# A change to a kernel

A Trainium2 kernel in raw Bass for eight cores. Each change is traced through the code before it is run; then its result is given, and at the end why.

## The inputs

From the reference program:

~~~python
kernel_name = 'mk_conv_preact_d1_conv_nchw128_79d41f'
_drawn_inputs = setup_inputs
def setup_inputs(seed: int = 0):
    np.random.seed(seed)
    _w = jnp.asarray
    def _rec_inputs():
        import jax
        import jax.numpy as jnp
        _gk = jax.random.key(seed)
        x = -8.268e-05 + 0.9999 * jax.random.normal(jax.random.fold_in(_gk, 1), (8, 128, 224, 224), jnp.float32)
        return x
    x = _rec_inputs()
    def _L0_conv_setup():
        import jax, jax.numpy as jnp
        import numpy as np
        WS = 7
        NUM_HEADS = 4
        key = jax.random.key(seed)
        k1, k2, k3 = jax.random.split(key, 3)
        B, C, H, W = (8, 128, 224, 224)
        x = jax.random.normal(k1, (B, C, H, W), dtype=jnp.float32)
        w_qkv = jax.random.normal(k2, (3 * C, C), dtype=jnp.float32) * C ** (-0.5)
        w_proj = jax.random.normal(k3, (C, C), dtype=jnp.float32) * C ** (-0.5)
        return {'x': x, 'w_qkv': w_qkv, 'w_proj': w_proj}
    _L0_conv_all = _L0_conv_setup()
    _L0_conv_in = {k: v for k, v in _L0_conv_all.items() if k in ('w_qkv', 'w_proj', )}
    del _L0_conv_all
    return {
        "x": x,
        "L0_conv_w_qkv": _L0_conv_in["w_qkv"],
        "L0_conv_w_proj": _L0_conv_in["w_proj"],
    }
def setup_inputs(seed=0):
    import zlib
    import numpy as np
    out = dict(_drawn_inputs(seed))
    spreads = {}
    factors = {}
    for name, (base, spread) in spreads.items():
        noise = np.random.default_rng([zlib.crc32(name.encode()), seed]).standard_normal(out[name].shape)
        drawn = base * np.exp(spread * noise) if base else spread * noise
        out[name] = jnp.asarray(drawn.astype(out[name].dtype))
    for name, factor in factors.items():
        out[name] = (out[name] * factor).astype(out[name].dtype)
    return out
~~~

## The kernel

This version passes the check below.

~~~python
import concourse.bass as bass
from concourse import mybir
from contextlib import ExitStack
FP32 = mybir.dt.float32
FP32R = mybir.dt.float32r
ALU = mybir.AluOpType
ACT = mybir.ActivationFunctionType
AX = mybir.AxisListType
WS = 7
N = WS * WS
NH = 4
GROUPS = 32
EPS = 1e-5
def window_attention_groupnorm_kernel(nc, x, w_qkv_t, w_proj_t, group_mean, out):
    P, PIXELS = x.shape
    C = P
    HD = C // NH
    SCALE = HD ** -0.5
    OCT = 8
    TOK = OCT * N
    UNIT = 2 * OCT
    UTOK = UNIT * N
    NUNIT = PIXELS // UTOK
    PAIRS = UNIT // 2
    PN = PAIRS * N
    HALF = P // 2
    UPS = 2
    STRIP = UPS * UTOK
    STRIPS = PIXELS // STRIP
    SLOTS = STRIPS // 2
    PIECES = STRIP // TOK
    COUNTS = PIXELS // TOK
    SLACK = HALF - N + 1
    BANK = 512
    RING = 2
    EXPS = 4
    assert NUNIT * UTOK == PIXELS and STRIPS * STRIP == PIXELS and STRIPS == 2 * SLOTS
    EARLY = 20
    EARLY_SHARE, LATE_SHARE = EARLY / STRIPS, (STRIPS - EARLY) / STRIPS
    WARM_COUNT, WARM_MEAN, WARM_COEF = 8, 1, 2
    LATE_STEPS = 4
    BETWEEN, VAR, DEV, GROUP_STEPS = 2, 3, 4, 6
    COEF_STEPS = 2
    PADS = 14
    LEAD = 2
    TAIL = NUNIT - 4
    LEAD_P = (LEAD + 2, LEAD + 5)
    VALUES_FROM, ATTEND_FROM = 1, 2
    ctx = ExitStack()
    with ctx:
        def sb(name, shape, dtype=FP32):
            return ctx.enter_context(nc.sbuf_tensor(name, shape, dtype))
        def pb(name, shape):
            return ctx.enter_context(nc.psum_tensor(name, shape, FP32))
        def sem(name):
            return ctx.enter_context(nc.semaphore(name))
        w_qkv = sb("w_qkv", [P, 3 * C])
        w_proj = sb("w_proj", [P, C])
        w_high = sb("w_high", [P, 2, C], FP32R)
        w_low = sb("w_low", [P, 2, C], FP32R)
        bias = sb("bias", [P, 2])
        group = sb("group", [P, P])
        bn = sb("bn", [P, COUNTS, 6])
        mv_early = sb("mv_early", [P, 2])
        mv_share = sb("mv_share", [P, 2])
        mv_late = sb("mv_late", [P, 2])
        mv = sb("mv", [P, 2])
        apart = sb("apart", [P, 1])
        between = sb("between", [P, 1])
        var = sb("var", [P, 1])
        minus_mean = sb("minus_mean", [P, 1])
        dev = sb("dev", [P, 1])
        spread = sb("spread", [P, 1])
        gvar = sb("gvar", [P, 1])
        minus_half = sb("minus_half", [P, 1])
        coef = sb("coef", [P, 2])
        pixels = sb("pixels", [P, SLOTS, STRIP])
        xn = sb("xn", [P, 2, UNIT, HALF])
        xn_high = sb("xn_high", [P, 2, UTOK], FP32R)
        xn_low = sb("xn_low", [P, 2, UTOK], FP32R)
        keys = sb("keys", [P, 2, UTOK + SLACK])
        queries = sb("queries", [P, 2, UTOK])
        values = sb("values", [P, RING, PAIRS, C])
        expd = sb("expd", [P, EXPS, NH, PN])
        att = sb("att", [P, RING, NH, PN])
        smax = sb("smax", [P, PN])
        half = sb("half", [P, 2, PN])
        den = sb("den", [P, 2, PN])
        rden = sb("rden", [P, 2, PN])
        att_out = sb("att_out", [P, 2, PAIRS, 2, N])
        ps_s = pb("ps_scores", [P, NH, BANK])
        ps_o = pb("ps_out", [P, 2, BANK])
        ps_even = pb("ps_even", [P, BANK])
        ps_odd = pb("ps_odd", [P, BANK])
        GCOL = BANK - 1
        s_w = sem("weights_loaded")
        s_pad = sem("pads_set")
        s_x = [sem(f"strip_loaded{i}") for i in range(SLOTS)]
        s_piece = [sem(f"last_counted_octet_loaded{i}") for i in range(PIECES)]
        s_st = [sem(f"strip_stored{i}") for i in range(SLOTS)]
        s_bn = sem("strip_counted")
        s_early = sem("early_stats_steps_done")
        s_gm = sem("group_mean_in_psum")
        s_c = sem("group_steps_done")
        s_gv = sem("group_var_in_psum")
        s_cp = sem("coef_steps_done")
        s_wh = sem("weights_high_ready")
        s_bias_ps = sem("bias_in_psum")
        s_bias = sem("bias_copied")
        s_last = sem("odd_late_attention_ready")
        s_tail = sem("late_octet_residual_added")
        s_xh = sem("unit_high_ready")
        s_k_ps = sem("octet_k_in_psum")
        s_q_ps = sem("octet_q_in_psum")
        s_v_ps = sem("octet_v_in_psum")
        s_s = sem("scores_in_psum")
        s_max = sem("max_ready")
        s_sub = sem("max_subtracted")
        s_e = sem("exp_ready")
        s_half = sem("half_sums_ready")
        s_den = sem("denominator_ready")
        s_r = sem("reciprocal_ready")
        s_o_ps = sem("attended_in_psum")
        s_p = [sem(f"octet{o}_projected") for o in range(2)]
        s_low = sem("unit_low_ready")
        s_xn = sem("unit_normalised")
        s_k_copied = [sem(f"octet{o}_k_copied") for o in range(2)]
        s_q_copied = [sem(f"octet{o}_q_copied") for o in range(2)]
        s_v_copied = [sem(f"octet{o}_v_copied") for o in range(2)]
        s_free = sem("scores_used")
        s_att = sem("attention_ready")
        s_o = sem("attended_copied")
        s_res = sem("octet_residual_added")
        s_warm = sem("strips_counted_so_far")
        s_mean = sem("channel_mean_ready")
        s_spread = sem("spread_ready")
        s_shift = sem("shift_ready")
        s_wl = sem("weights_low_ready")
        def need(eng, semaphore, value):
            if value > 0:
                eng.wait_ge(semaphore, value)
        def plain(ap):
            return ap.bitcast(FP32)
        def octet_pixels(g):
            return pixels[:, g // PIECES % SLOTS, g % PIECES * TOK:(g % PIECES + 1) * TOK]
        def unit_pixels(u):
            return pixels[:, u // UPS % SLOTS, u % UPS * UTOK:(u % UPS + 1) * UTOK]
        def by_window(ap):
            return ap.rearrange("p (w n) -> p w n", n=N)
        def unit_tokens(u):
            return xn[:, u % 2, :, 0:N]
        counted = list(range(SLOTS, STRIPS)) + list(range(SLOTS))
        def loads_before(s):
            return (2 if s < SLOTS else 3) - (s % SLOTS == counted[-1])
        def attended_banks(u):
            return ps_o if u < TAIL else ps_s[:, 2:4, :] if u % 2 else ps_s[:, 0:2, :]
        def projected_banks(u):
            return ps_s[:, 0:2, :] if u >= TAIL and u % 2 == 0 else ps_o
        def steps(stages, end=NUNIT):
            offsets = [offset for _, offset in stages]
            for t in range(-max(offsets), end):
                for stage, offset in stages:
                    if 0 <= t + offset < NUNIT:
                        stage(t + offset)
        block = ctx.enter_context(nc.Block())
        @block.sync
        def _(sp):
            def load(s):
                sp.dma_start(pixels[:, s % SLOTS, :],
                             x[:, s * STRIP:(s + 1) * STRIP]).then_inc(s_x[s % SLOTS], 16)
            for n, s in enumerate(counted[:-1]):
                need(sp, s_bn, n - SLOTS + 1)
                load(s)
                if n == 1:
                    sp.dma_start(w_qkv[:, :], w_qkv_t).then_inc(s_w, 16)
                    sp.dma_start(w_proj[:, :], w_proj_t).then_inc(s_w, 16)
                    sp.dma_start(group[:, :], group_mean).then_inc(s_w, 16)
            sp.wait_ge(s_bn, SLOTS)
            for o in range(PIECES):
                g = counted[-1] * PIECES + o
                sp.dma_start(octet_pixels(g), x[:, g * TOK:(g + 1) * TOK]).then_inc(s_piece[o], 16)
            sp.wait_ge(s_bn, STRIPS - 4).then_inc(s_warm, 1)
            sp.wait_ge(s_bn, STRIPS).then_inc(s_warm, 1)
            for s in range(STRIPS - UPS):
                if (s + 1) * UPS < TAIL:
                    sp.wait_ge(s_o_ps, LEAD + (s + 1) * UPS + 1)
                else:
                    sp.wait_ge(s_tail, 2)
                sp.dma_start(out[:, s * STRIP:(s + 1) * STRIP],
                             pixels[:, s % SLOTS, :]).then_inc(s_st[s % SLOTS], 16)
                if 0 < s <= SLOTS:
                    sp.wait_ge(s_st[s - 1], 16)
                    load(s - 1 + SLOTS)
            for u in range(TAIL, NUNIT):
                for o in range(2):
                    sp.wait_ge(s_tail, 2 * (u - TAIL + 1) + o + 1)
                    sp.dma_start(out[:, (2 * u + o) * TOK:(2 * u + o + 1) * TOK],
                                 octet_pixels(2 * u + o)).then_inc(s_st[u // UPS % SLOTS], 16)
            for slot in range(SLOTS):
                sp.wait_ge(s_st[slot], 16 * (1 + (2 * UPS if slot >= TAIL // UPS % SLOTS else 1)))
        @block.gpsimd
        def _(pool):
            pool.memset(xn[:, :, :, :], 0.0).then_inc(s_pad, 1)
            pool.memset(plain(xn_high[:, :, :]), 0.0).then_inc(s_pad, 1)
            pool.memset(plain(xn_low[:, :, :]), 0.0).then_inc(s_pad, 1)
            pool.memset(keys[:, :, :], 0.0).then_inc(s_pad, 1)
            pool.memset(queries[:, :, :], 0.0).then_inc(s_pad, 1)
            pool.memset(values[:, :, :, :], 0.0).then_inc(s_pad, 1)
            pool.memset(att[:, :, :, :], 0.0).then_inc(s_pad, 1)
            pool.memset(att_out[:, :, :, :, :], 0.0).then_inc(s_pad, 1)
            pool.memset(plain(w_high[:, :, :]), 0.0).then_inc(s_pad, 1)
            pool.memset(plain(w_low[:, :, :]), 0.0).then_inc(s_pad, 1)
            pool.memset(mv[:, :], 0.0).then_inc(s_pad, 1)
            pool.memset(spread[:, :], 0.0).then_inc(s_pad, 1)
            pool.memset(coef[:, :], 0.0).then_inc(s_pad, 1)
            pool.memset(minus_half[:, :], -0.5).then_inc(s_pad, 1)
            pool.wait_ge(s_pad, PADS)
            def low_part(u):
                pool.wait_ge(s_xh, u + 1)
                pool.tensor_tensor(xn_low[:, u % RING, :], unit_pixels(u), plain(xn_high[:, u % RING, :]),
                                   ALU.subtract).then_inc(s_low, 1)
            for u in range(RING):
                low_part(u)
            pool.wait_ge(s_bias_ps, 1)
            pool.wait_ge(s_c, GROUP_STEPS)
            pool.tensor_tensor(coef[:, 0:1], gvar[:, :], minus_half[:, :], ALU.pow).then_inc(s_cp, 1)
            pool.wait_ge(s_cp, 1)
            pool.tensor_tensor(coef[:, 1:2], minus_mean[:, :], coef[:, 0:1],
                               ALU.mult).then_inc(s_cp, 1)
            pool.wait_ge(s_cp, COEF_STEPS).then_inc(s_shift, 1)
            def sum_halves(u):
                a = expd[:, u % EXPS, :, :]
                pool.wait_ge(s_e, u + 1)
                need(pool, s_den, u)
                pool.tensor_tensor(half[:, :, :], a[:, 0:2, :], a[:, 2:4, :],
                                   ALU.add).then_inc(s_half, 1)
            def sum_heads(u):
                pool.wait_ge(s_half, u + 1)
                need(pool, s_r, u - 1)
                pool.tensor_tensor(den[:, u % 2, :], half[:, 0, :], half[:, 1, :],
                                   ALU.add).then_inc(s_den, 1)
            def normalise_attention(u):
                pool.wait_ge(s_r, u + 1)
                pool.wait_ge(s_o_ps, LEAD + u - RING + 1)
                pool.tensor_tensor(att[:, u % RING, :, :], expd[:, u % EXPS, :, :],
                                   rden[:, u % 2, :].unsqueeze(1).broadcast_to([P, NH, PN]),
                                   ALU.mult).then_inc(s_last if u == TAIL + 1 else s_att, 1)
            def next_low_part(u):
                if u >= RING:
                    low_part(u)
            steps([(sum_halves, -2), (sum_heads, -2), (next_low_part, 1), (normalise_attention, -3)])
            normalise_attention(NUNIT - 3)
            sum_halves(NUNIT - 2)
            sum_heads(NUNIT - 2)
            sum_halves(NUNIT - 1)
            sum_heads(NUNIT - 1)
            normalise_attention(NUNIT - 2)
        @block.scalar
        def _(act):
            def loaded(u):
                s = u // UPS
                act.wait_ge(s_x[s % SLOTS], 16 * loads_before(s))
            def high_part(u):
                loaded(u)
                act.wait_ge(s_k_ps, 2 * (LEAD + u - RING + 1))
                act.activation(xn_high[:, u % RING, :], unit_pixels(u), ACT.Copy).then_inc(s_xh, 1)
            for u in range(RING):
                high_part(u)
            act.wait_ge(s_w, 48)
            act.wait_ge(s_cp, 1)
            act.activation(w_high[:, :, :].rearrange("p a c -> p (a c)"), w_qkv[:, 0:2 * C],
                           ACT.Copy, scale=coef[:, 0:1]).then_inc(s_wh, 1)
            act.wait_ge(s_cp, COEF_STEPS)
            act.wait_ge(s_bias, 1)
            def next_high_part(u):
                if u >= RING:
                    high_part(u)
            def normalise(u):
                loaded(u)
                act.wait_ge(s_v_ps, 2 * (LEAD + u - RING + 1))
                act.activation(unit_tokens(u), by_window(unit_pixels(u)), ACT.Identity,
                               scale=coef[:, 0:1], bias=coef[:, 1:2]).then_inc(s_xn, 1)
            def copy_q(u, o, ps, copied):
                act.wait_ge(s_q_ps, 2 * (LEAD + u) + o + 1)
                act.wait_ge(s_s, LEAD + u - RING + 1)
                act.activation(queries[:, u % RING, o * TOK:(o + 1) * TOK], ps[:, 0:TOK],
                               ACT.Identity, bias=bias[:, 0:1]).then_inc(copied, 1)
            def copy_k(u, o, ps, copied):
                act.wait_ge(s_k_ps, 2 * (LEAD + u) + o + 1)
                act.wait_ge(s_s, LEAD + u - RING + 1)
                act.activation(keys[:, u % RING, o * TOK:(o + 1) * TOK], ps[:, 0:TOK],
                               ACT.Identity, bias=bias[:, 1:2]).then_inc(copied, 1)
            def copy_v(u, o, ps, copied):
                act.wait_ge(s_v_ps, 2 * (LEAD + u) + o + 1)
                act.wait_ge(s_o_ps, LEAD + u - RING + 1)
                act.activation(values[:, u % RING, o * PAIRS // 2:(o + 1) * PAIRS // 2, :],
                               ps[:, :].rearrange("p (a c) -> p a c", c=C),
                               ACT.Copy).then_inc(copied, 1)
            def copy_first_k(u):
                copy_k(u, 0, ps_even, s_k_copied[0])
            def copy_first_q(u):
                copy_q(u, 0, ps_odd, s_q_copied[0])
            def copy_second_q(u):
                copy_q(u, 1, ps_even, s_q_copied[1])
            def copy_first_v(u):
                copy_v(u, 0, ps_even, s_v_copied[0])
            def copy_second_v(u):
                copy_v(u, 1, ps_odd, s_v_copied[1])
            def copy_second_k(u):
                copy_k(u, 1, ps_odd, s_k_copied[1])
            def exp(u):
                a = expd[:, u % EXPS, :, :]
                act.wait_ge(s_sub, u + 1)
                act.activation(a, a, ACT.Exp, scale=-SCALE).then_inc(s_e, 1)
            def copy_attended(u):
                act.wait_ge(s_o_ps, LEAD + u + 1)
                act.wait_ge(s_p[1], LEAD_P[1] + u - 1)
                act.activation(att_out[:, u % 2, :, :, :].rearrange("p a j n -> p j a n"),
                               attended_banks(u)[:, :, 0:PN].rearrange("p j (a n) -> p j a n", n=N),
                               ACT.Copy).then_inc(s_o, 1)
            steps([(copy_first_k, 0), (copy_first_q, 0), (copy_second_q, 0), (copy_second_k, 0),
                   (normalise, -2), (next_high_part, 2), (copy_attended, -4), (exp, -1),
                   (copy_first_v, -2), (copy_second_v, -2)], NUNIT - 1)
            copy_first_k(NUNIT - 1)
            copy_first_q(NUNIT - 1)
            copy_second_q(NUNIT - 1)
            copy_second_k(NUNIT - 1)
            normalise(NUNIT - 3)
            copy_attended(NUNIT - 5)
            exp(NUNIT - 2)
            copy_first_v(NUNIT - 3)
            normalise(NUNIT - 2)
            copy_second_v(NUNIT - 3)
            exp(NUNIT - 1)
            copy_attended(NUNIT - 4)
            normalise(NUNIT - 1)
            copy_first_v(NUNIT - 2)
            copy_second_v(NUNIT - 2)
            copy_attended(NUNIT - 3)
            copy_first_v(NUNIT - 1)
            copy_second_v(NUNIT - 1)
            copy_attended(NUNIT - 2)
            copy_attended(NUNIT - 1)
        @block.tensor
        def _(pe):
            def keep_warm(matmuls):
                for _ in range(matmuls):
                    pe.matmul(ps_odd[:, 0:TOK], queries[:, 0, 0:C], queries[:, 0, 0:TOK],
                              start=True, stop=True)
            def normalisation():
                pe.wait_ge(s_warm, 1).then_inc(s_warm, -1)
                keep_warm(WARM_COUNT)
                pe.wait_ge(s_warm, 1).then_inc(s_warm, -1)
                keep_warm(WARM_MEAN)
                pe.wait_ge(s_mean, 1).then_inc(s_mean, -1)
                pe.matmul(ps_s[:, 0, GCOL:GCOL + 1], group[:, :], mv[:, 0:1], start=True,
                          stop=True).then_inc(s_gm, 1)
                pe.wait_ge(s_spread, 1).then_inc(s_spread, -1)
                pe.matmul(ps_s[:, 0, GCOL:GCOL + 1], group[:, :], spread[:, :], start=True,
                          stop=True).then_inc(s_gv, 1)
                keep_warm(WARM_COEF)
                pe.wait_ge(s_shift, 1).then_inc(s_shift, -1)
                for w in range(2):
                    mm = pe.matmul(ps_s[:, 1, GCOL - w:GCOL - w + 1], w_qkv[:, w * C:(w + 1) * C],
                                   coef[:, 1:2], start=True, stop=True)
                mm.then_inc(s_bias_ps, 1)
                pe.wait_ge(s_wl, 1).then_inc(s_wl, -1)
            def three_passes(ps, w, u, o):
                high = xn_high[:, u % RING, o * TOK:(o + 1) * TOK]
                low = xn_low[:, u % RING, o * TOK:(o + 1) * TOK]
                pe.matmul(ps[:, 0:TOK], w_high[:, w, :], high, start=True, stop=False)
                pe.matmul(ps[:, 0:TOK], w_high[:, w, :], low, start=False, stop=False)
                return pe.matmul(ps[:, 0:TOK], w_low[:, w, :], high, start=False, stop=True)
            def project_v(u, o, ps):
                for a in range(PAIRS // 2):
                    w = o * OCT + 2 * a
                    mm = pe.matmul(ps[:, a * C:(a + 1) * C],
                                   xn[:, u % 2, w:w + 2, :].rearrange("p j n -> p (j n)"),
                                   w_qkv[:, 2 * C:3 * C], start=True, stop=True)
                return mm
            def first_k(u):
                pe.wait_ge(s_low, 1).then_inc(s_low, -1)
                pe.wait_ge(s_v_copied[0], 1).then_inc(s_v_copied[0], -1)
                three_passes(ps_even, 1, u, 0).then_inc(s_k_ps, 1)
            def first_q(u):
                pe.wait_ge(s_v_copied[1], 1).then_inc(s_v_copied[1], -1)
                three_passes(ps_odd, 0, u, 0).then_inc(s_q_ps, 1)
            def second_q(u):
                pe.wait_ge(s_k_copied[0], 1).then_inc(s_k_copied[0], -1)
                three_passes(ps_even, 0, u, 1).then_inc(s_q_ps, 1)
            def second_k(u):
                pe.wait_ge(s_q_copied[0], 1).then_inc(s_q_copied[0], -1)
                three_passes(ps_odd, 1, u, 1).then_inc(s_k_ps, 1)
            def first_v(u):
                pe.wait_ge(s_xn, 1).then_inc(s_xn, -1)
                project_v(u, 0, ps_even).then_inc(s_v_ps, 1)
            def second_v(u):
                project_v(u, 1, ps_odd).then_inc(s_v_ps, 1)
            def copied(semaphore):
                pe.wait_ge(semaphore, 1).then_inc(semaphore, -1)
            def scores(u):
                pe.wait_ge(s_q_copied[1], 1).then_inc(s_q_copied[1], -1)
                pe.wait_ge(s_k_copied[1], 1).then_inc(s_k_copied[1], -1)
                pe.wait_ge(s_free, 1).then_inc(s_free, -1)
                for a in range(PAIRS):
                    for j in range(2):
                        t = (2 * a + j) * N
                        for h in range(NH):
                            rows = slice(h * HD, (h + 1) * HD)
                            mm = pe.matmul(ps_s[j * HALF:(j + 1) * HALF, h, a * N:(a + 1) * N],
                                           keys[rows, u % RING, t:t + HALF],
                                           queries[rows, u % RING, t:t + N], start=True, stop=True)
                mm.then_inc(s_s, 1)
            def attend_in(u, banks):
                for a in range(PAIRS):
                    for j in range(2):
                        rows = slice(j * HALF, j * HALF + N)
                        for h in range(NH):
                            mm = pe.matmul(banks[h * HD:(h + 1) * HD, j, a * N:(a + 1) * N],
                                           values[rows, u % RING, a, h * HD:(h + 1) * HD],
                                           att[rows, u % RING, h, a * N:(a + 1) * N],
                                           start=True, stop=True)
                mm.then_inc(s_o_ps, 1)
            def attend(u):
                pe.wait_ge(s_att, 1).then_inc(s_att, -1)
                pe.wait_ge(s_res, 2).then_inc(s_res, -2)
                attend_in(u, ps_o)
            def project(u, o, banks=ps_o):
                tokens = att_out[:, u % RING, :, :, :].rearrange("p a j n -> p (a j n)")
                pe.matmul(banks[:, o, 0:TOK], w_proj[:, :], tokens[:, o * TOK:(o + 1) * TOK],
                          start=True, stop=True).then_inc(s_p[o], 1)
            def project_first(u):
                pe.wait_ge(s_o, 1).then_inc(s_o, -1)
                project(u, 0)
            def project_second(u):
                project(u, 1)
            def step(turn, t):
                first_k(t)
                first_q(t)
                project_second(t - 5)
                second_q(t)
                second_k(t)
                with pe.If(turn >= ATTEND_FROM):
                    attend(t - 4)
                scores(t)
                with pe.If(turn >= VALUES_FROM):
                    first_v(t - 2)
                    second_v(t - 2)
                    project_first(t - 4)
            pe.wait_ge(s_w, 48)
            pe.wait_ge(s_pad, PADS)
            def given(semaphore, count):
                pe.wait_ge(s_pad, PADS).then_inc(semaphore, count)
            given(s_low, LEAD)
            given(s_xn, LEAD)
            given(s_k_copied[0], LEAD)
            given(s_q_copied[0], LEAD)
            given(s_q_copied[1], LEAD)
            given(s_k_copied[1], LEAD)
            given(s_v_copied[0], LEAD + 3)
            given(s_v_copied[1], LEAD + 3)
            given(s_free, LEAD + 1)
            given(s_att, LEAD)
            given(s_res, 2 * (LEAD + 1))
            given(s_o, LEAD_P[0])
            given(s_warm, 2)
            given(s_mean, 1)
            given(s_spread, 1)
            given(s_shift, 1)
            given(s_wl, 1)
            with pe.Fori(0, 2) as round_:
                normalisation()
                first = ATTEND_FROM - ATTEND_FROM * round_
                with pe.Fori(first, round_ * (NUNIT // 2 - ATTEND_FROM - 1) + ATTEND_FROM + 1) as turn:
                    step(turn, 0)
                    step(turn, 1)
            def project_late(u):
                pe.wait_ge(s_o, 1).then_inc(s_o, -1)
                project(u, 0, projected_banks(u))
                project(u, 1, projected_banks(u))
            project_second(TAIL - 1)
            with pe.Fori(0, 2) as late:
                pe.wait_ge(s_att, 1).then_inc(s_att, -1)
                pe.wait_ge(s_free, 1).then_inc(s_free, -1)
                attend_in(TAIL, attended_banks(TAIL))
                with pe.If(late < 1):
                    copied(s_v_copied[0])
                    first_v(NUNIT - 2)
                    copied(s_v_copied[1])
                    second_v(NUNIT - 2)
                pe.wait_ge(s_last, 1).then_inc(s_last, -1)
                attend_in(TAIL + 1, attended_banks(TAIL + 1))
                project_late(TAIL)
                with pe.If(late < 1):
                    copied(s_v_copied[0])
                    first_v(NUNIT - 1)
                    copied(s_v_copied[1])
                    second_v(NUNIT - 1)
                pe.wait_ge(s_res, 2).then_inc(s_res, -2)
                project_late(TAIL + 1)
                with pe.If(late < 1):
                    copied(s_v_copied[0])
                    copied(s_v_copied[1])
        @block.vector
        def _(dve):
            def aggregate(to, first, last):
                return dve.bn_aggr(
                    to, bn[:, first * PIECES:last * PIECES, :].rearrange("p a t -> p (a t)"))
            for n, s in enumerate(counted):
                if n < STRIPS - 1:
                    dve.wait_ge(s_x[s % SLOTS], 16 * (n // SLOTS + 1))
                for o in range(PIECES):
                    if n == STRIPS - 1:
                        dve.wait_ge(s_piece[o], 16)
                    ins = dve.bn_stats(bn[:, n * PIECES + o, :], octet_pixels(s * PIECES + o))
                ins.then_inc(s_bn, 1)
                if n == EARLY:
                    dve.wait_ge(s_bn, EARLY)
                    aggregate(mv_early[:, :], 0, EARLY).then_inc(s_early, 1)
                    dve.wait_ge(s_early, 1)
                    dve.tensor_scalar(mv_share[:, :], mv_early[:, :], EARLY_SHARE, None,
                                      ALU.mult).then_inc(s_early, 1)
            dve.wait_ge(s_bn, STRIPS)
            aggregate(mv_late[:, :], EARLY, STRIPS).then_inc(s_early, 1)
            dve.wait_ge(s_pad, PADS)
            dve.wait_ge(s_early, 3)
            dve.wait_ge(s_gm, 1)
            dve.scalar_tensor_tensor(mv[:, 0:1], mv_late[:, 0:1], LATE_SHARE, mv_share[:, 0:1], ALU.mult,
                                     ALU.add).then_inc(s_mean, 1)
            dve.tensor_tensor(apart[:, :], mv_early[:, 0:1], mv_late[:, 0:1],
                              ALU.subtract).then_inc(s_early, 1)
            dve.scalar_tensor_tensor(mv[:, 1:2], mv_late[:, 1:2], LATE_SHARE, mv_share[:, 1:2], ALU.mult,
                                     ALU.add).then_inc(s_c, 1)
            dve.wait_ge(s_early, LATE_STEPS)
            dve.scalar_tensor_tensor(between[:, :], apart[:, :], EARLY_SHARE * LATE_SHARE, apart[:, :],
                                     ALU.mult, ALU.mult).then_inc(s_c, 1)
            dve.wait_ge(s_c, BETWEEN)
            dve.tensor_tensor(var[:, :], between[:, :], mv[:, 1:2], ALU.add).then_inc(s_c, 1)
            dve.wait_ge(s_gm, 2)
            dve.wait_ge(s_c, VAR)
            dve.tensor_tensor(dev[:, :], mv[:, 0:1], ps_s[:, 0, GCOL:GCOL + 1],
                              ALU.subtract).then_inc(s_c, 1)
            dve.wait_ge(s_c, DEV)
            dve.wait_ge(s_gv, 1)
            dve.scalar_tensor_tensor(spread[:, :], dev[:, :], dev[:, :], var[:, :], ALU.mult,
                                     ALU.add).then_inc(s_spread, 1)
            dve.tensor_tensor(minus_mean[:, :], dev[:, :], mv[:, 0:1], ALU.subtract).then_inc(s_c, 1)
            dve.wait_ge(s_gv, 2)
            dve.tensor_scalar(gvar[:, :], ps_s[:, 0, GCOL:GCOL + 1], EPS, None, ALU.add).then_inc(s_c, 1)
            dve.wait_ge(s_wh, 1)
            dve.scalar_tensor_tensor(w_low[:, :, :].rearrange("p a c -> p (a c)"), w_qkv[:, 0:2 * C],
                                     coef[:, 0:1], plain(w_high[:, :, :]).rearrange("p a c -> p (a c)"),
                                     ALU.mult, ALU.subtract).then_inc(s_wl, 1)
            dve.wait_ge(s_bias_ps, 2)
            dve.tensor_scalar(bias[:, 0:1], ps_s[:, 1, GCOL:GCOL + 1], 1.0, None, ALU.mult)
            dve.tensor_scalar(bias[:, 1:2], ps_s[:, 1, GCOL - 1:GCOL], 1.0, None,
                              ALU.mult).then_inc(s_bias, 1)
            def max_of_heads(u):
                dve.wait_ge(s_s, LEAD + u + 1)
                need(dve, s_sub, u)
                dve.tensor_reduce(smax[:, :], ps_s[:, :, 0:PN].rearrange("p h n -> p n h"), AX.X,
                                  ALU.max).then_inc(s_max, 1)
            def subtract_max(u):
                dve.wait_ge(s_max, u + 1)
                need(dve, s_den, u - EXPS + 3)
                dve.tensor_tensor(expd[:, u % EXPS, :, :],
                                  smax[:, :].unsqueeze(1).broadcast_to([P, NH, PN]),
                                  ps_s[:, :, 0:PN], ALU.subtract).then_inc(s_sub, 1)
                dve.wait_ge(s_sub, u + 1).then_inc(s_free, 1)
            def reciprocal(u):
                dve.wait_ge(s_den, u + 1)
                dve.reciprocal(rden[:, u % 2, :], den[:, u % 2, :]).then_inc(s_r, 1)
            def add_residual(u, o):
                dve.wait_ge(s_p[o], LEAD_P[o] + u + 1)
                px = unit_pixels(u)[:, o * TOK:(o + 1) * TOK]
                add = dve.tensor_tensor(px, projected_banks(u)[:, o, 0:TOK], px, ALU.add)
                add.then_inc(s_res if u < TAIL - 1 else s_tail, 1)
            def add_first_residual(u):
                add_residual(u, 0)
            def add_second_residual(u):
                add_residual(u, 1)
            def normalise_last(u):
                dve.wait_ge(s_r, u + 1)
                dve.wait_ge(s_e, u + 1)
                dve.wait_ge(s_o_ps, LEAD + u - RING + 1)
                dve.tensor_tensor(att[:, u % RING, :, :], expd[:, u % EXPS, :, :],
                                  rden[:, u % 2, :].unsqueeze(1).broadcast_to([P, NH, PN]),
                                  ALU.mult).then_inc(s_last, 1)
            steps([(add_first_residual, -5), (add_second_residual, -5), (reciprocal, -2),
                   (max_of_heads, 0), (subtract_max, 0)])
            add_first_residual(TAIL - 1)
            add_second_residual(TAIL - 1)
            dve.wait_ge(s_tail, 2).then_inc(s_res, 2)
            reciprocal(NUNIT - 2)
            reciprocal(NUNIT - 1)
            add_first_residual(TAIL)
            add_second_residual(TAIL)
            dve.wait_ge(s_tail, 4).then_inc(s_free, 1)
            normalise_last(NUNIT - 1)
            add_first_residual(TAIL + 1)
            add_second_residual(TAIL + 1)
            dve.wait_ge(s_tail, 6).then_inc(s_res, 2)
            for u in range(TAIL + 2, NUNIT):
                add_first_residual(u)
                add_second_residual(u)
def kernel(x, L0_conv_w_qkv, L0_conv_w_proj):
    import numpy as np
    import concourse.bacc as bacc
    from concourse.bass_utils import run_bass_kernel_spmd
    x = np.asarray(x)
    B, C, H, W = x.shape
    windows = x.reshape(B, C, H // WS, WS, W // WS, WS).transpose(0, 1, 2, 4, 3, 5)
    windows = np.ascontiguousarray(windows).reshape(B, C, H * W)
    size = C // GROUPS
    shared = {
        "w_qkv_t": np.ascontiguousarray(np.asarray(L0_conv_w_qkv).T),
        "w_proj_t": np.ascontiguousarray(np.asarray(L0_conv_w_proj).T),
        "group_mean": np.kron(np.eye(GROUPS, dtype=np.float32),
                              np.full((size, size), 1.0 / size, np.float32)),
    }
    maps = [{"x": windows[b], **shared} for b in range(B)]
    nc = bacc.Bacc("TRN2", target_bir_lowering=False, num_devices=B)
    args = [nc.dram_tensor(n, a.shape, FP32, kind="ExternalInput").ap() for n, a in maps[0].items()]
    out = nc.dram_tensor("out", windows.shape[1:], FP32, kind="ExternalOutput").ap()
    window_attention_groupnorm_kernel(nc, *args, out)
    r = run_bass_kernel_spmd(nc, maps, core_ids=list(range(B)))
    y = np.stack([r.results[b]["out"] for b in range(B)])
    y = y.reshape(B, C, H // WS, W // WS, WS, WS).transpose(0, 1, 2, 4, 3, 5)
    return np.ascontiguousarray(y).reshape(B, C, H, W)
~~~

## The check

Each version is built for the chip and then run in the instruction-level simulator with its race detector on. The run must end, and the outputs must be finite and agree with the reference within bounds. A version can fail by a data race, a semaphore race, a deadlock, NaN or inf, wrong values, a read of memory that it has not written, or a refusal by the build. The simulator fills memory that was never written with NaN and refuses most reads of bytes that still belong to an earlier tile.

## Change 1, to the kernel above

~~~diff
--- before.py
+++ after.py
@@ -35,13 +35,13 @@
     RING = 2
     EXPS = 4
     assert NUNIT * UTOK == PIXELS and STRIPS * STRIP == PIXELS and STRIPS == 2 * SLOTS
-    EARLY = 20
+    EARLY = 26
     EARLY_SHARE, LATE_SHARE = EARLY / STRIPS, (STRIPS - EARLY) / STRIPS
     WARM_COUNT, WARM_MEAN, WARM_COEF = 8, 1, 2
     LATE_STEPS = 4
     BETWEEN, VAR, DEV, GROUP_STEPS = 2, 3, 4, 6
     COEF_STEPS = 2
-    PADS = 14
+    PADS = 15
     LEAD = 2
     TAIL = NUNIT - 4
     LEAD_P = (LEAD + 2, LEAD + 5)
@@ -56,6 +56,8 @@
             return ctx.enter_context(nc.semaphore(name))
         w_qkv = sb("w_qkv", [P, 3 * C])
         w_proj = sb("w_proj", [P, C])
+        w_proj_high = sb("w_proj_high", [P, C], FP32R)
+        w_proj_low = sb("w_proj_low", [P, C], FP32R)
         w_high = sb("w_high", [P, 2, C], FP32R)
         w_low = sb("w_low", [P, 2, C], FP32R)
         bias = sb("bias", [P, 2])
@@ -80,6 +82,7 @@
         xn_low = sb("xn_low", [P, 2, UTOK], FP32R)
         keys = sb("keys", [P, 2, UTOK + SLACK])
         queries = sb("queries", [P, 2, UTOK])
+        att_out = queries[:, :, :].rearrange("p r (a j n) -> p r a j n", j=2, n=N)
         values = sb("values", [P, RING, PAIRS, C])
         expd = sb("expd", [P, EXPS, NH, PN])
         att = sb("att", [P, RING, NH, PN])
@@ -87,7 +90,8 @@
         half = sb("half", [P, 2, PN])
         den = sb("den", [P, 2, PN])
         rden = sb("rden", [P, 2, PN])
-        att_out = sb("att_out", [P, 2, PAIRS, 2, N])
+        att_high = sb("att_out_high", [P, 2, PAIRS, 2, N], FP32R)
+        att_low = sb("att_out_low", [P, 2, PAIRS, 2, N], FP32R)
         ps_s = pb("ps_scores", [P, NH, BANK])
         ps_o = pb("ps_out", [P, 2, BANK])
         ps_even = pb("ps_even", [P, BANK])
@@ -107,6 +111,9 @@
         s_wh = sem("weights_high_ready")
         s_bias_ps = sem("bias_in_psum")
         s_bias = sem("bias_copied")
+        s_ph = sem("output_weights_high_ready")
+        s_pl = sem("output_weights_low_ready")
+        s_oh = sem("attended_high_ready")
         s_last = sem("odd_late_attention_ready")
         s_tail = sem("late_octet_residual_added")
         s_xh = sem("unit_high_ready")
@@ -207,7 +214,8 @@
             pool.memset(queries[:, :, :], 0.0).then_inc(s_pad, 1)
             pool.memset(values[:, :, :, :], 0.0).then_inc(s_pad, 1)
             pool.memset(att[:, :, :, :], 0.0).then_inc(s_pad, 1)
-            pool.memset(att_out[:, :, :, :, :], 0.0).then_inc(s_pad, 1)
+            pool.memset(plain(att_high[:, :, :, :, :]), 0.0).then_inc(s_pad, 1)
+            pool.memset(plain(att_low[:, :, :, :, :]), 0.0).then_inc(s_pad, 1)
             pool.memset(plain(w_high[:, :, :]), 0.0).then_inc(s_pad, 1)
             pool.memset(plain(w_low[:, :, :]), 0.0).then_inc(s_pad, 1)
             pool.memset(mv[:, :], 0.0).then_inc(s_pad, 1)
@@ -215,6 +223,9 @@
             pool.memset(coef[:, :], 0.0).then_inc(s_pad, 1)
             pool.memset(minus_half[:, :], -0.5).then_inc(s_pad, 1)
             pool.wait_ge(s_pad, PADS)
+            pool.wait_ge(s_ph, 1)
+            pool.tensor_tensor(w_proj_low[:, :], w_proj[:, :], plain(w_proj_high[:, :]),
+                               ALU.subtract).then_inc(s_pl, 1)
             def low_part(u):
                 pool.wait_ge(s_xh, u + 1)
                 pool.tensor_tensor(xn_low[:, u % RING, :], unit_pixels(u), plain(xn_high[:, u % RING, :]),
@@ -264,9 +275,10 @@
                 loaded(u)
                 act.wait_ge(s_k_ps, 2 * (LEAD + u - RING + 1))
                 act.activation(xn_high[:, u % RING, :], unit_pixels(u), ACT.Copy).then_inc(s_xh, 1)
+            act.wait_ge(s_w, 48)
+            act.activation(w_proj_high[:, :], w_proj[:, :], ACT.Copy).then_inc(s_ph, 1)
             for u in range(RING):
                 high_part(u)
-            act.wait_ge(s_w, 48)
             act.wait_ge(s_cp, 1)
             act.activation(w_high[:, :, :].rearrange("p a c -> p (a c)"), w_qkv[:, 0:2 * C],
                            ACT.Copy, scale=coef[:, 0:1]).then_inc(s_wh, 1)
@@ -315,11 +327,12 @@
             def copy_attended(u):
                 act.wait_ge(s_o_ps, LEAD + u + 1)
                 act.wait_ge(s_p[1], LEAD_P[1] + u - 1)
-                act.activation(att_out[:, u % 2, :, :, :].rearrange("p a j n -> p j a n"),
+                to = att_high[:, u % 2, :, :, :] if u < TAIL else att_out[:, u % 2, :, :, :]
+                act.activation(to.rearrange("p a j n -> p j a n"),
                                attended_banks(u)[:, :, 0:PN].rearrange("p j (a n) -> p j a n", n=N),
-                               ACT.Copy).then_inc(s_o, 1)
+                               ACT.Copy).then_inc(s_oh if u < TAIL else s_o, 1)
             steps([(copy_first_k, 0), (copy_first_q, 0), (copy_second_q, 0), (copy_second_k, 0),
-                   (normalise, -2), (next_high_part, 2), (copy_attended, -4), (exp, -1),
+                   (normalise, -2), (copy_attended, -4), (next_high_part, 2), (exp, -1),
                    (copy_first_v, -2), (copy_second_v, -2)], NUNIT - 1)
             copy_first_k(NUNIT - 1)
             copy_first_q(NUNIT - 1)
@@ -425,10 +438,14 @@
                 pe.wait_ge(s_att, 1).then_inc(s_att, -1)
                 pe.wait_ge(s_res, 2).then_inc(s_res, -2)
                 attend_in(u, ps_o)
-            def project(u, o, banks=ps_o):
-                tokens = att_out[:, u % RING, :, :, :].rearrange("p a j n -> p (a j n)")
-                pe.matmul(banks[:, o, 0:TOK], w_proj[:, :], tokens[:, o * TOK:(o + 1) * TOK],
-                          start=True, stop=True).then_inc(s_p[o], 1)
+            def project(u, o):
+                def tokens(part):
+                    flat = part[:, u % RING, :, :, :].rearrange("p a j n -> p (a j n)")
+                    return flat[:, o * TOK:(o + 1) * TOK]
+                pe.matmul(ps_o[:, o, 0:TOK], w_proj_high[:, :], tokens(att_high), start=True, stop=False)
+                pe.matmul(ps_o[:, o, 0:TOK], w_proj_low[:, :], tokens(att_high), start=False, stop=False)
+                pe.matmul(ps_o[:, o, 0:TOK], w_proj_high[:, :], tokens(att_low), start=False,
+                          stop=True).then_inc(s_p[o], 1)
             def project_first(u):
                 pe.wait_ge(s_o, 1).then_inc(s_o, -1)
                 project(u, 0)
@@ -448,6 +465,7 @@
                     second_v(t - 2)
                     project_first(t - 4)
             pe.wait_ge(s_w, 48)
+            pe.wait_ge(s_pl, 1)
             pe.wait_ge(s_pad, PADS)
             def given(semaphore, count):
                 pe.wait_ge(s_pad, PADS).then_inc(semaphore, count)
@@ -476,8 +494,11 @@
                     step(turn, 1)
             def project_late(u):
                 pe.wait_ge(s_o, 1).then_inc(s_o, -1)
-                project(u, 0, projected_banks(u))
-                project(u, 1, projected_banks(u))
+                tokens = att_out[:, u % RING, :, :, :].rearrange("p a j n -> p (a j n)")
+                for o in range(2):
+                    pe.matmul(projected_banks(u)[:, o, 0:TOK], w_proj[:, :],
+                              tokens[:, o * TOK:(o + 1) * TOK],
+                              start=True, stop=True).then_inc(s_p[o], 1)
             project_second(TAIL - 1)
             with pe.Fori(0, 2) as late:
                 pe.wait_ge(s_att, 1).then_inc(s_att, -1)
@@ -575,6 +596,13 @@
                 px = unit_pixels(u)[:, o * TOK:(o + 1) * TOK]
                 add = dve.tensor_tensor(px, projected_banks(u)[:, o, 0:TOK], px, ALU.add)
                 add.then_inc(s_res if u < TAIL - 1 else s_tail, 1)
+            def low_of_attended(u):
+                dve.wait_ge(s_oh, u + 1)
+                dve.wait_ge(s_p[1], LEAD_P[1] + u - 1)
+                dve.tensor_tensor(att_low[:, u % 2, :, :, :].rearrange("p a j n -> p j a n"),
+                                  ps_o[:, :, 0:PN].rearrange("p j (a n) -> p j a n", n=N),
+                                  plain(att_high[:, u % 2, :, :, :]).rearrange("p a j n -> p j a n"),
+                                  ALU.subtract).then_inc(s_o, 1)
             def add_first_residual(u):
                 add_residual(u, 0)
             def add_second_residual(u):
@@ -587,7 +615,7 @@
                                   rden[:, u % 2, :].unsqueeze(1).broadcast_to([P, NH, PN]),
                                   ALU.mult).then_inc(s_last, 1)
             steps([(add_first_residual, -5), (add_second_residual, -5), (reciprocal, -2),
-                   (max_of_heads, 0), (subtract_max, 0)])
+                   (low_of_attended, -4), (max_of_heads, 0), (subtract_max, 0)])
             add_first_residual(TAIL - 1)
             add_second_residual(TAIL - 1)
             dve.wait_ge(s_tail, 2).then_inc(s_res, 2)
~~~

### Trace

1. Hunks in order.
 - `EARLY = 26`, `PADS = 15`: the statistics split and the pad count.
 - New `w_proj_high`, `w_proj_low`, `att_high`, `att_low` (FP32R). `att_out` becomes a view of `queries`. New semaphores `s_ph`, `s_pl`, `s_oh`.
 - Pool: the memset of `att_out` becomes two memsets; `w_proj_low` is made.
 - Scalar: `s_w` wait moves up; `w_proj_high` is made; `copy_attended` goes to `att_high` with `s_oh` below TAIL, otherwise to `att_out` with `s_o`; it now precedes `next_high_part`.
 - Tensor: `project` takes three passes on `ps_o`; `s_pl` wait; `project_late` keeps fp32.
 - Vector: `low_of_attended` reads `ps_o` and `att_high`, writes `att_low`, increments `s_o`; placed at -4.

2. Numbers: TOK 392, UTOK 784, NUNIT 64, STRIPS 32, SLOTS 16, TAIL 60, LEAD_P (4, 7). Pads: xn, xn_high, xn_low, keys, queries, values, att, att_high, att_low, w_high, w_low, mv, spread, coef, minus_half make 15, equal to `PADS`.

3. Space in bytes per partition. w_qkv 1536, three w_proj tensors 1536, w_high and w_low 2048, group 512, bn 3072: 8704. pixels 100352 gives 109056; xn 8192, xn_high and xn_low 12544, keys 6400, queries 6272 give 142464. values 8192, expd 25088, att 12544 give 188288. smax 1568, half, den, rden 9408 give 199264. att_high and att_low 12544 give 211808. The 14 small tensors hold 80 bytes: 211888. The Trainium skill's SBUF page leaves about 208 KiB, 212992 bytes. Even with 64 bytes per small tensor the total is 212704, so it fits narrowly.

4. EARLY. At `n == 26` the code waits `s_bn` 26, so strips 0..25 are counted; `aggregate(…, 0, EARLY)` takes 104 records and the late one 24. The shares are 26/32 and 6/32, and `between` uses their product. The steps on `s_early` keep their count of 4. The Trainium skill does not give a length limit for this aggregation; the printed lines show nothing refused.

5. Start-up: does the moved `s_w` wait close a ring? SP issues the weights at n == 1 without waiting on any engine. ACT then writes all of `w_proj_high` and increments `s_ph`; Pool subtracts and increments `s_pl`; PE waits `s_pl`. ACT's `high_part(0)` waits `s_k_ps` 2, from the two warm steps, after PE has those weights. There is no ring. `w_proj` reaches Pool through `s_w` then `s_ph`, and both new weight tensors are wholly written before PE reads them.

6. Warm trips. Round 0 runs turn 2 once, two steps; round 1 runs turns 0..31. `given(s_o, 4)` covers the two warm `project_first` and those for units -2 and -1. These read zeroed `att_high` and `att_low` after `PADS`. The first `low_of_attended(0)` supplies the token for unit 0, as ACT did earlier.

7. Data path for unit u below 60. PE `attend(u)` increments `s_o_ps` to u+3; ACT waits for it, writes `att_high[u%2]`, increments `s_oh`; DVE waits `s_oh` u+1 and reads the same banks. Could ACT and DVE read one bank at once, which the PSUM page calls a collision? `s_oh` comes from ACT's completed copy, so the reads are sequential. PE's next write to `ps_o` is `project_first(u)`, behind `s_o`, which DVE's subtraction raises. Between them PE writes `ps_s`, `ps_even` and `ps_odd`.

8. Buffer reuse. Both the copy and the subtraction wait `s_p[1]` ≥ u+6. The count after `project_second(v)` is 2+(v+5)+1 = v+8, so u+6 means unit u-2 is projected. That projection lies behind `s_o` from `low_of_attended(u-2)`, so DVE's own read of the old `att_high` is also finished. For u = 0 the value 6 is project_second(-2), reached in step 3.

9. Can one `s_o` increment serve a wrong wait? `low_of_attended(u+1)` needs `attend(u+1)`, issued on PE after `project_first(u)` has taken its token. The late ones come from ACT: unit 60's needs `attend_in(TAIL)`, after unit 59's token is consumed. Units 61 and 60 may be outstanding together, both from ACT in order.

10. Deadlock at middle trip t = 30. DVE: residual 25, reciprocal 28, low 26, max 30. PE: project_second 25, attend 26, scores 30, values 28, project_first 26. Low 26 needs ACT copy 26, which needs attend 26, which needs residual 25 (earlier on DVE) and attention 26. Pool makes attention 26 at its trip 29, after low part 30, which needs high part 30 from ACT's trip 28. ACT's trip 30 reaches copy 26 after `copy_second_k(30)` and normalise 28, which needs values 26 from PE step 28. Nothing there depends on DVE's max 30. The swapped `next_high_part(32)` needs only k of unit 30, and its consumer is Pool trip 31. `exp(29)` needs subtract 29 from DVE's previous trip.

11. Last trip: DVE t = 63 runs low 59, needing ACT's `copy_attended(59)`, which stands before `exp(62)` in the epilogue, after `normalise(61)` whose `s_v_ps` 124 is met by values 59. PE then projects 59 in step 63. DVE produces exactly units 0..59; ACT gives `s_o` for 60..63.

12. The alias, the boldest reuse: does `att_out` overwrite live queries? `copy_attended(60)` waits `s_o_ps` 63, from `attend_in(60)`, issued after `scores(63)`. The TensorE page says matmuls complete in program order, so all reads of `queries` are over, and scores 63 itself waited for the last query copies. Slot 0 is rewritten by unit 62 behind `s_p[1]` ≥ 68, which is project_late of unit 60. The view splits 784 as 8×2×49, the layout the old tensor had.

13. Legality. The DVE subtraction has one PSUM input and one SBUF input, three free dims (2, 8, 49), matching the three-dimensional tensor_tensor form, and fp32 sizes. All operands start at partition 0. Matmuls pair FP32R with FP32R, one bank of 392 columns; `start=True` only on the first pass, and no other group enters that bank until the third. Pool's new operands are SBUF only.

14. Values. high·high + low·high + high·low drops only low·low, as the q and k products do. The low part is taken from PSUM minus the rounded high, so token layout agrees: both outputs use "p j a n" over the same shape.

15. Weighing: no fault was met. The riskiest access is the late write through `queries`, closed by `act.wait_ge(s_o_ps, LEAD + u + 1)`; next is DVE's read of `ps_o`, closed by `dve.wait_ge(s_oh, u + 1)`. The remaining doubt is the narrow SBUF total and a builder rule on the longer aggregation. The version is expected to pass.

Verdict before the run: it passes the check (chance of passing: 85 in 100).

### Result

The version passed the check. It also gave the right result on a Trainium2 chip.

## Why change 1 passed

A near version deadlocked:

~~~text
DeadlockException: Deadlock detected!
simulate(): machine quiescent with 7 timeline(s) still parked — deadlock:
  The program has branches, so an instruction said to be still to come may never run.
  Core 0: PE is stuck at I-3389 (EventSemaphore, just before kernel.py:443): attended_copied (Sem176) is 0 and must be >= 1. Everything found on this core that adds to it has run; DVE I-4599 (TensorTensor, kernel.py:597) is the last in program order.
[cut]
~~~

From that version to this one:

~~~diff
--- before.py
+++ after.py
@@ -83,4 +83,5 @@
         keys = sb("keys", [P, 2, UTOK + SLACK])
         queries = sb("queries", [P, 2, UTOK])
+        att_out = queries[:, :, :].rearrange("p r (a j n) -> p r a j n", j=2, n=N)
         values = sb("values", [P, RING, PAIRS, C])
         expd = sb("expd", [P, EXPS, NH, PN])
@@ -327,7 +328,8 @@
                 act.wait_ge(s_o_ps, LEAD + u + 1)
                 act.wait_ge(s_p[1], LEAD_P[1] + u - 1)
-                act.activation(att_high[:, u % 2, :, :, :].rearrange("p a j n -> p j a n"),
+                to = att_high[:, u % 2, :, :, :] if u < TAIL else att_out[:, u % 2, :, :, :]
+                act.activation(to.rearrange("p a j n -> p j a n"),
                                attended_banks(u)[:, :, 0:PN].rearrange("p j (a n) -> p j a n", n=N),
-                               ACT.Copy).then_inc(s_oh, 1)
+                               ACT.Copy).then_inc(s_oh if u < TAIL else s_o, 1)
             steps([(copy_first_k, 0), (copy_first_q, 0), (copy_second_q, 0), (copy_second_k, 0),
                    (normalise, -2), (copy_attended, -4), (next_high_part, 2), (exp, -1),
@@ -437,5 +439,5 @@
                 pe.wait_ge(s_res, 2).then_inc(s_res, -2)
                 attend_in(u, ps_o)
-            def project(u, o, banks=ps_o):
+            def project(u, o):
                 def tokens(part):
                     flat = part[:, u % RING, :, :, :].rearrange("p a j n -> p (a j n)")
@@ -493,6 +495,9 @@
             def project_late(u):
                 pe.wait_ge(s_o, 1).then_inc(s_o, -1)
-                project(u, 0, projected_banks(u))
-                project(u, 1, projected_banks(u))
+                tokens = att_out[:, u % RING, :, :, :].rearrange("p a j n -> p (a j n)")
+                for o in range(2):
+                    pe.matmul(projected_banks(u)[:, o, 0:TOK], w_proj[:, :],
+                              tokens[:, o * TOK:(o + 1) * TOK],
+                              start=True, stop=True).then_inc(s_p[o], 1)
             project_second(TAIL - 1)
             with pe.Fori(0, 2) as late:
~~~

The easiest place to break is the supply of `s_o` at the end. DVE's `(low_of_attended, -4)` runs only inside `steps`, whose last t is 63, so it covers units 0 to 59: 60 increments. With the 4 given that makes 64. PE's `project_first` takes 2 in the warm turn and 62 for units -2 to 59, also 64. The first `project_late`, for unit 60, therefore finds zero unless another engine supplies a token.

`.then_inc(s_oh if u < TAIL else s_o, 1)` makes ACT supply it for units 60 to 63. The near version sent every copy to `s_oh`, which nothing waits on for those units. Its message says `attended_copied` "is 0 and must be >= 1" and that everything found that adds to it has run, the last adder being a DVE TensorTensor: `low_of_attended` for unit 59, the only DVE instruction that adds to `s_o`. All 64 tokens were added and the count is 0, so the PE wait is the 65th, that of `project_late(60)`. The rule, a `wait_ge` that is not yet met needs an increment still to come, rests on the code's counts and the message.

The late copies now write fp32 through the `queries` view. `act.wait_ge(s_o_ps, LEAD + u + 1)` is 63 for unit 60, reached after `scores(63)`, so no live query is overwritten.

The trace in hindsight. The forecast was right. Steps 9 and 11 decided it: ACT gives `s_o` for units 60 to 63 while DVE gives exactly units 0 to 59, the supply the near version lacked.

Step 5 is false in "`high_part(0)` waits `s_k_ps` 2, from the two warm steps": each step adds 2 through `first_k` and `second_k`, so the first warm step alone reaches 2. The no-ring finding stands, because ACT raises `s_ph`, which `s_pl` needs, before `high_part(0)`, and waits only `s_w` for it.

Step 4 is false in "strips 0..25 are counted": `counted` begins at strip 16, so the first 26 are strips 16 to 31 and then 0 to 9. The records are indexed by `n`, so the 104 and 24 stand.

Step 10 is false in "needs only k of unit 30": `high_part(32)` also waits in `loaded(32)` for the third load of slot 0. SP issues that load once `attend(4)` has run and strip 0 is stored, so the finding of no deadlock stands.

The pass settles step 15's open doubts: the narrow space total and the longer aggregation were both accepted.

To carry over. When a completion signal moves to a new stage on another engine, count that stage's last trip against the consumer's epilogue: units handled after the loop still need an engine that increments the semaphore they wait on.
